# Setup block reordered: projection loop ahead of the mixing-weight and lambda arithmetic on ScalarE and VectorE, with factor loads held back and split

A Trainium2 kernel in raw Bass, reviewed for correctness before it was run.

## The reference

~~~python
import numpy as np
import jax
import jax.numpy as jnp
def _softmax(x, axis=-1):
    return jax.nn.softmax(x, axis=axis)
def _gelu(x):
    return jax.nn.gelu(x, approximate=True)
def _silu(x):
    return jax.nn.silu(x)
def _sigmoid(x):
    return jax.nn.sigmoid(x)
def _layernorm(x, axis=-1, eps=1e-05):
    m = jnp.mean(x, axis=axis, keepdims=True)
    v = jnp.var(x, axis=axis, keepdims=True)
    return (x - m) / jnp.sqrt(v + eps)
def _scatter_add(tgt, idx, src, axis=0):
    return tgt.at[idx].add(src)
def _segment_sum(src, seg, n):
    return jax.ops.segment_sum(src, seg, n)
kernel_name = 'mk_hybrid_d1_jaxref_r8_451470'
def setup_inputs(seed: int=0):
    np.random.seed(seed)
    _w = jnp.asarray
    def _L0_attn_a_setup():
        import jax, jax.numpy as jnp
        import numpy as np
        D_MODEL = 128
        NUM_HEADS = 16
        D_HEAD = D_MODEL // NUM_HEADS
        LAMBDA_INIT = 0.8
        EPS = 1e-05
        key = jax.random.key(seed)
        ks = jax.random.split(key, 10)
        B, N = (2, 256)
        def xav(k, shape):
            fan_in, fan_out = (shape[0], shape[1])
            lim = np.sqrt(6.0 / (fan_in + fan_out))
            return jax.random.uniform(k, shape, jnp.float32, -lim, lim)
        return {'X': jax.random.normal(ks[0], (B, N, D_MODEL), jnp.float32), 'Wq': xav(ks[1], (D_MODEL, 2 * D_MODEL)), 'Wk': xav(ks[2], (D_MODEL, 2 * D_MODEL)), 'Wv': xav(ks[3], (D_MODEL, 2 * D_MODEL)), 'Wo': xav(ks[4], (2 * D_MODEL, D_MODEL)), 'lambda_q1': jax.random.normal(ks[5], (NUM_HEADS, D_HEAD), jnp.float32), 'lambda_k1': jax.random.normal(ks[6], (NUM_HEADS, D_HEAD), jnp.float32), 'lambda_q2': jax.random.normal(ks[7], (NUM_HEADS, D_HEAD), jnp.float32), 'lambda_k2': jax.random.normal(ks[8], (NUM_HEADS, D_HEAD), jnp.float32), 'rms_scale': jnp.ones((2 * D_HEAD,), jnp.float32)}
    _L0_attn_a_in = _L0_attn_a_setup()
    def _L0_attn_b_setup():
        import jax, jax.numpy as jnp
        import numpy as np
        MODEL_DIM = 128
        NUM_HEADS = 16
        HEAD_DIM = MODEL_DIM // NUM_HEADS
        EPS = 1e-12
        CHUNK = 128
        def _pos_elu(t):
            return jax.nn.elu(t) + 1.0
        def _linear_attention(q, k, v):
            b, h, l, d = q.shape
            nc = l // CHUNK
            qc = jnp.moveaxis(q.reshape(b, h, nc, CHUNK, d), 2, 0)
            kc = jnp.moveaxis(k.reshape(b, h, nc, CHUNK, d), 2, 0)
            vc = jnp.moveaxis(v.reshape(b, h, nc, CHUNK, d), 2, 0)
            mask = jnp.tril(jnp.ones((CHUNK, CHUNK), dtype=q.dtype))
            def step(carry, inp):
                S, z = carry
                qb, kb, vb = inp
                scores = jnp.einsum('bhcd,bhsd->bhcs', qb, kb) * mask
                num = jnp.einsum('bhcd,bhde->bhce', qb, S) + jnp.einsum('bhcs,bhse->bhce', scores, vb)
                den = jnp.einsum('bhcd,bhd->bhc', qb, z) + scores.sum(-1)
                out = num / den[..., None] + EPS
                S = S + jnp.einsum('bhsd,bhse->bhde', kb, vb)
                z = z + kb.sum(axis=2)
                return ((S, z), out)
            S0 = jnp.zeros((b, h, d, d), dtype=q.dtype)
            z0 = jnp.zeros((b, h, d), dtype=q.dtype)
            _, outs = jax.lax.scan(step, (S0, z0), (qc, kc, vc))
            return jnp.moveaxis(outs, 0, 1).transpose(0, 3, 1, 2, 4).reshape(b, h * 0 + l // l, 0, 0) if False else outs
        key = jax.random.key(seed)
        kx, kq, kk, kv, ko = jax.random.split(key, 5)
        b, l = (4, 512)
        x = jax.random.normal(kx, (b, l, MODEL_DIM), dtype=jnp.float32)
        Wq = 0.02 * jax.random.normal(kq, (MODEL_DIM, MODEL_DIM), dtype=jnp.float32)
        Wk = 0.02 * jax.random.normal(kk, (MODEL_DIM, MODEL_DIM), dtype=jnp.float32)
        Wv = 0.02 * jax.random.normal(kv, (MODEL_DIM, MODEL_DIM), dtype=jnp.float32)
        Wo = 0.02 * jax.random.normal(ko, (MODEL_DIM, MODEL_DIM), dtype=jnp.float32)
        return {'x': x, 'Wq': Wq, 'Wk': Wk, 'Wv': Wv, 'Wo': Wo}
    _L0_attn_b_in = _L0_attn_b_setup()
    def _L0_ffn_setup():
        import jax, jax.numpy as jnp
        import numpy as np
        TOP_K = 32
        TEMPERATURE = 1.0
        PARAM_SCALE = 0.02
        def _compose_weight(logits, A, B):
            vals, idx = jax.lax.top_k(logits, TOP_K)
            w = jax.nn.softmax(vals / TEMPERATURE)
            A_sel = A[idx]
            B_sel = B[idx]
            return jnp.einsum('k,kir,kro->io', w, A_sel, B_sel)
        key = jax.random.key(seed)
        ks = jax.random.split(key, 7)
        B, S, D, F, P, R = (2, 128, 128, 512, 32, 64)
        x = jax.random.normal(ks[0], (B, S, D), dtype=jnp.float32)
        fc1_A = jax.random.normal(ks[1], (P, D, R), dtype=jnp.float32) * PARAM_SCALE
        fc1_B = jax.random.normal(ks[2], (P, R, F), dtype=jnp.float32) * PARAM_SCALE
        fc2_A = jax.random.normal(ks[3], (P, F, R), dtype=jnp.float32) * PARAM_SCALE
        fc2_B = jax.random.normal(ks[4], (P, R, D), dtype=jnp.float32) * PARAM_SCALE
        fc1_logits = jax.random.normal(ks[5], (P,), dtype=jnp.float32)
        fc2_logits = jax.random.normal(ks[6], (P,), dtype=jnp.float32)
        return {'x': x, 'fc1_A': fc1_A, 'fc1_B': fc1_B, 'fc2_A': fc2_A, 'fc2_B': fc2_B, 'fc1_logits': fc1_logits, 'fc2_logits': fc2_logits}
    _L0_ffn_in = _L0_ffn_setup()
    _d = {'L0_attn_a_X': _L0_attn_a_in['X'], 'L0_attn_a_Wq': _L0_attn_a_in['Wq'], 'L0_attn_a_Wk': _L0_attn_a_in['Wk'], 'L0_attn_a_Wv': _L0_attn_a_in['Wv'], 'L0_attn_a_Wo': _L0_attn_a_in['Wo'], 'L0_attn_a_lambda_q1': _L0_attn_a_in['lambda_q1'], 'L0_attn_a_lambda_k1': _L0_attn_a_in['lambda_k1'], 'L0_attn_a_lambda_q2': _L0_attn_a_in['lambda_q2'], 'L0_attn_a_lambda_k2': _L0_attn_a_in['lambda_k2'], 'L0_attn_a_rms_scale': _L0_attn_a_in['rms_scale'], 'L0_attn_b_Wq': _L0_attn_b_in['Wq'], 'L0_attn_b_Wk': _L0_attn_b_in['Wk'], 'L0_attn_b_Wv': _L0_attn_b_in['Wv'], 'L0_attn_b_Wo': _L0_attn_b_in['Wo'], 'L0_ffn_fc1_A': _L0_ffn_in['fc1_A'], 'L0_ffn_fc1_B': _L0_ffn_in['fc1_B'], 'L0_ffn_fc2_A': _L0_ffn_in['fc2_A'], 'L0_ffn_fc2_B': _L0_ffn_in['fc2_B'], 'L0_ffn_fc1_logits': _L0_ffn_in['fc1_logits'], 'L0_ffn_fc2_logits': _L0_ffn_in['fc2_logits']}
    _x0 = _d['L0_attn_a_X']
    _d['L0_attn_a_X'] = jax.random.normal(jax.random.fold_in(jax.random.key(seed), 1), (8, 256, 128), dtype=_x0.dtype)
    del _x0
    return _d
def reference(L0_attn_a_X, L0_attn_a_Wq, L0_attn_a_Wk, L0_attn_a_Wv, L0_attn_a_Wo, L0_attn_a_lambda_q1, L0_attn_a_lambda_k1, L0_attn_a_lambda_q2, L0_attn_a_lambda_k2, L0_attn_a_rms_scale, L0_attn_b_Wq, L0_attn_b_Wk, L0_attn_b_Wv, L0_attn_b_Wo, L0_ffn_fc1_A, L0_ffn_fc1_B, L0_ffn_fc2_A, L0_ffn_fc2_B, L0_ffn_fc1_logits, L0_ffn_fc2_logits):
    def _L0_attn_a_ref(X, Wq, Wk, Wv, Wo, lambda_q1, lambda_k1, lambda_q2, lambda_k2, rms_scale):
        import jax, jax.numpy as jnp
        import numpy as np
        D_MODEL = 128
        NUM_HEADS = 16
        D_HEAD = D_MODEL // NUM_HEADS
        LAMBDA_INIT = 0.8
        EPS = 1e-05
        B, N, _ = X.shape
        H, Dh = (NUM_HEADS, D_HEAD)
        Q = (X @ Wq).reshape(B, N, H, 2 * Dh).transpose(0, 2, 1, 3)
        K = (X @ Wk).reshape(B, N, H, 2 * Dh).transpose(0, 2, 1, 3)
        V = (X @ Wv).reshape(B, N, H, 2 * Dh).transpose(0, 2, 1, 3)
        Q1, Q2 = (Q[..., :Dh], Q[..., Dh:])
        K1, K2 = (K[..., :Dh], K[..., Dh:])
        lam = jnp.exp(jnp.sum(lambda_q1 * lambda_k1, -1)) - jnp.exp(jnp.sum(lambda_q2 * lambda_k2, -1)) + LAMBDA_INIT
        scaling = 1.0 / np.sqrt(Dh)
        causal = jnp.tril(jnp.ones((N, N), bool))
        neg_inf = jnp.float32(-jnp.inf)
        A1 = jnp.einsum('bhqd,bhkd->bhqk', Q1, K1) * scaling
        A2 = jnp.einsum('bhqd,bhkd->bhqk', Q2, K2) * scaling
        A1 = jnp.where(causal, A1, neg_inf)
        A2 = jnp.where(causal, A2, neg_inf)
        attn = jax.nn.softmax(A1, axis=-1) - lam[None, :, None, None] * jax.nn.softmax(A2, axis=-1)
        O = jnp.einsum('bhqk,bhkd->bhqd', attn, V)
        rms = jnp.sqrt(jnp.mean(O * O, axis=-1, keepdims=True) + EPS)
        O = O / rms * rms_scale
        O = O * (1.0 - LAMBDA_INIT)
        O = O.transpose(0, 2, 1, 3).reshape(B, N, H * 2 * Dh)
        return O @ Wo
    def _L0_attn_b_ref(x, Wq, Wk, Wv, Wo):
        import jax, jax.numpy as jnp
        import numpy as np
        MODEL_DIM = 128
        NUM_HEADS = 16
        HEAD_DIM = MODEL_DIM // NUM_HEADS
        EPS = 1e-12
        CHUNK = 128
        def _pos_elu(t):
            return jax.nn.elu(t) + 1.0
        def _linear_attention(q, k, v):
            b, h, l, d = q.shape
            nc = l // CHUNK
            qc = jnp.moveaxis(q.reshape(b, h, nc, CHUNK, d), 2, 0)
            kc = jnp.moveaxis(k.reshape(b, h, nc, CHUNK, d), 2, 0)
            vc = jnp.moveaxis(v.reshape(b, h, nc, CHUNK, d), 2, 0)
            mask = jnp.tril(jnp.ones((CHUNK, CHUNK), dtype=q.dtype))
            def step(carry, inp):
                S, z = carry
                qb, kb, vb = inp
                scores = jnp.einsum('bhcd,bhsd->bhcs', qb, kb) * mask
                num = jnp.einsum('bhcd,bhde->bhce', qb, S) + jnp.einsum('bhcs,bhse->bhce', scores, vb)
                den = jnp.einsum('bhcd,bhd->bhc', qb, z) + scores.sum(-1)
                out = num / den[..., None] + EPS
                S = S + jnp.einsum('bhsd,bhse->bhde', kb, vb)
                z = z + kb.sum(axis=2)
                return ((S, z), out)
            S0 = jnp.zeros((b, h, d, d), dtype=q.dtype)
            z0 = jnp.zeros((b, h, d), dtype=q.dtype)
            _, outs = jax.lax.scan(step, (S0, z0), (qc, kc, vc))
            return jnp.moveaxis(outs, 0, 1).transpose(0, 3, 1, 2, 4).reshape(b, h * 0 + l // l, 0, 0) if False else outs
        b, l, D = x.shape
        h, d = (NUM_HEADS, HEAD_DIM)
        q = (x @ Wq.T).reshape(b, l, h, d).transpose(0, 2, 1, 3)
        k = (x @ Wk.T).reshape(b, l, h, d).transpose(0, 2, 1, 3)
        v = (x @ Wv.T).reshape(b, l, h, d).transpose(0, 2, 1, 3)
        q = _pos_elu(q)
        k = _pos_elu(k)
        outs = _linear_attention(q, k, v)
        nc = l // CHUNK
        attn = outs.transpose(1, 0, 3, 2, 4).reshape(b, l, D)
        return attn @ Wo.T
    def _L0_ffn_ref(x, fc1_A, fc1_B, fc2_A, fc2_B, fc1_logits, fc2_logits):
        import jax, jax.numpy as jnp
        import numpy as np
        TOP_K = 32
        TEMPERATURE = 1.0
        PARAM_SCALE = 0.02
        def _compose_weight(logits, A, B):
            vals, idx = jax.lax.top_k(logits, TOP_K)
            w = jax.nn.softmax(vals / TEMPERATURE)
            A_sel = A[idx]
            B_sel = B[idx]
            return jnp.einsum('k,kir,kro->io', w, A_sel, B_sel)
        W1 = _compose_weight(fc1_logits, fc1_A, fc1_B)
        W2 = _compose_weight(fc2_logits, fc2_A, fc2_B)
        h = jax.nn.gelu(jnp.einsum('bsd,df->bsf', x, W1))
        return jnp.einsum('bsf,fd->bsd', h, W2)
    x = L0_attn_a_X
    x = x + _L0_attn_a_ref(_layernorm(x, axis=-1), L0_attn_a_Wq, L0_attn_a_Wk, L0_attn_a_Wv, L0_attn_a_Wo, L0_attn_a_lambda_q1, L0_attn_a_lambda_k1, L0_attn_a_lambda_q2, L0_attn_a_lambda_k2, L0_attn_a_rms_scale)
    x = x + _L0_ffn_ref(_layernorm(x, axis=-1), L0_ffn_fc1_A, L0_ffn_fc1_B, L0_ffn_fc2_A, L0_ffn_fc2_B, L0_ffn_fc1_logits, L0_ffn_fc2_logits)
    x = x + _L0_attn_b_ref(_layernorm(x, axis=-1), L0_attn_b_Wq, L0_attn_b_Wk, L0_attn_b_Wv, L0_attn_b_Wo)
    x = x + _L0_ffn_ref(_layernorm(x, axis=-1), L0_ffn_fc1_A, L0_ffn_fc1_B, L0_ffn_fc2_A, L0_ffn_fc2_B, L0_ffn_fc1_logits, L0_ffn_fc2_logits)
    return x
_drawn_inputs = setup_inputs
def setup_inputs(seed=0):
    import zlib
    import numpy as np
    out = dict(_drawn_inputs(seed))
    spreads = {'L0_attn_a_rms_scale': (1.0, 0.2)}
    factors = {'L0_attn_b_Wq': 49.958,
     'L0_attn_b_Wk': 37.628,
     'L0_attn_b_Wv': 5.54,
     'L0_attn_b_Wo': 5.47,
     'L0_ffn_fc1_A': 8.0,
     'L0_ffn_fc1_B': 8.0,
     'L0_ffn_fc2_A': 8.0,
     'L0_ffn_fc2_B': 8.0,
     'L0_ffn_fc1_logits': 8.0,
     'L0_ffn_fc2_logits': 8.0}
    for name, (base, spread) in spreads.items():
        noise = np.random.default_rng([zlib.crc32(name.encode()), seed]).standard_normal(out[name].shape)
        drawn = base * np.exp(spread * noise) if base else spread * noise
        out[name] = jnp.asarray(drawn.astype(out[name].dtype))
    for name, factor in factors.items():
        out[name] = (out[name] * factor).astype(out[name].dtype)
    return out
~~~

## The kernel before

This version passed the check below.

Parts that the change does not touch are left out, as marked.

~~~python
from contextlib import ExitStack
import numpy as np
import concourse.bass as bass
from concourse import mybir
F32 = mybir.dt.float32
BF16 = mybir.dt.bfloat16
I32 = mybir.dt.int32
ALU = mybir.AluOpType
ACT = mybir.ActivationFunctionType
AX = mybir.AxisListType.X
P = 128
SEQS, SEQ, D = 8, 256, 128
TILES = SEQS * SEQ // P
FIRST = 1
TPS = SEQ // P
HEADS, DH = 16, 8
DV = 2 * DH
MAPS = 2 * HEADS
F = 512
FCH = F // P
PRIMS, R = 32, 64
KR = PRIMS * R // P
LN_EPS = 1e-5
RMS_EPS = 1e-5
LIN_EPS = 1e-12
LAMBDA_INIT = 0.8
SCALE = float(1.0 / np.sqrt(DH))
NEG = -1e30
Q_PART = (0, 0, 1, 1, 0, 2)
K_PART = (0, 1, 0, 1, 2, 0)
TERMS = len(Q_PART)
SHIFT_ROWS = 2
SROWS = 96
XROWS = P
GMAPS = 16
GROUPS = SEQS * MAPS // GMAPS
UMAPS = 4
UNITS = SEQS * MAPS // UMAPS
UPG = GMAPS // UMAPS
UPS = MAPS // UMAPS
SLOTS = 16
BANKS_U = 3
L_SHIFT, L_EXP, L_PV, L_OT, L_VAUG = 4, 6, 7, 8, 5
L_DEN, L_DIFF, L_SQ, L_MS, L_NORM, L_OPT, L_OPROJ, L_STAT = 15, 16, 17, 18, 21, 22, 23, 23
ROOT_SEED = 0x5F3759DF
ROOT_STEPS, ROOT_FIRST = 11, 2
POINTS = 4
def live(index, count):
    return not isinstance(index, int) or 0 <= index < count
def past(value):
    return not isinstance(value, int) or value > 0
def repeat(eng, turns, turn):
    turn(0)
    with eng.Fori(1, turns) as it:
        turn(it)
def hybrid_kernel(nc, X, Wq, Wk, Wv, Wo, lq1, lk1, lq2, lk2, rms_scale, bWq, bWk, bWv, bWo,
                  fc1_A, fc1_B, fc2_A, fc2_B, fc1_logits, fc2_logits, out):
    x_tiles = X.rearrange("b (t p) d -> p (b t) d", p=P)
    out_tiles = out.rearrange("b (t p) d -> p (b t) d", p=P)
    parts_dram = nc.dram_tensor("qk_parts", (SEQS, 12, P, SEQ), BF16, kind="Internal").ap()
    with ExitStack() as ctx:
        def sb(name, shape, dt=F32):
            return ctx.enter_context(nc.sbuf_tensor(name, shape, dt))
        def sem(name):
            return ctx.enter_context(nc.semaphore(name))
        ps = ctx.enter_context(nc.psum_tensor("ps", [P, 8, 512], F32))
        xs = sb("xs", [P, TILES, D])
        moments = sb("moments", [P, TILES, 2])
        stats = sb("stats", [P, TILES, 6])
        moments_new = sb("moments_new", [P, 4, 2])
        rstd = sb("rstd", [P, TILES])
        std = sb("std", [P, TILES])
        eps = sb("eps", [P, 1])
# ... lines 74 to 85 left out
        lam_prod = sb("lam_prod", [P, 2, HEADS * DH])
        lam_sum = sb("lam_sum", [P, 2, HEADS])
        lam_exp = sb("lam_exp", [P, 2, HEADS])
        lam = sb("lam", [P, HEADS])
        logits = sb("logits", [P, 2, PRIMS])
        lg_negmax = sb("lg_negmax", [P, 2])
        lg_exp = sb("lg_exp", [P, 2, PRIMS])
        lg_sum = sb("lg_sum", [P, 2])
        lg_inv = sb("lg_inv", [P, 2])
        mix = sb("mix", [P, 2, PRIMS])
        mix_col = sb("mix_col", [P, 2, KR])
        w1 = sb("w1", [P, F])
        w2 = sb("w2", [P, FCH, D])
        values = sb("values", [P, TILES, HEADS, DV + 1])
        xn1 = sb("xn1", [P, 2, TPS, D])
        xnT1 = sb("xnT1", [P, 2, SEQ])
        qk_parts = sb("qk_parts_sb", [P, 2, 12, SEQ], BF16)
        qk_rest = sb("qk_rest", [P, 2, 2, 512])
        a1T = sb("a1T", [P, KR, P])
        a2T = sb("a2T", [P, 4, F])
        stack01 = sb("stack01", [P, 2, 2, GMAPS, SEQ], BF16)
# ... lines 107 to 118 left out
        a1, at = carve(0, (PRIMS * R,))
        b1, at = carve(at, (KR, F))
        a2, at = carve(at, (FCH, PRIMS * R))
        b2, at = carve(at, (KR, D))
        stack23, at = carve(0, (2, 2, GMAPS, SEQ), BF16)
        vaug, at = carve(at, (2, TPS, HEADS, DV + 1))
# ... lines 125 to 144 left out
        def fill_stacks(pool, slot, filled, before):
# ... lines 146 to 150 left out
            nc.gpsimd.memset(k[0:SROWS], 0.0).then_inc(filled, 1)
        x_in = [sem(f"x_in{i}") for i in range(4)]
        w_in = sem("w_in")
        tick_pool, tick_dve = sem("tick_pool"), sem("tick_dve")
        small_in = sem("small_in")
        rms_in = sem("rms_in")
        factors_in = [sem(f"factors_in{i}") for i in range(4)]
        consts = sem("consts")
        eps_done = sem("eps_done")
        stats_done = sem("stats_done")
        moments_done = sem("moments_done")
        std_done = sem("std_done")
        rstd_done = sem("rstd_done")
        xn_done = sem("xn_done")
        xT_done = sem("xT_done")
        xnT_done = sem("xnT_done")
        proj_done = sem("proj_done")
        high_done = sem("high_done")
        rest_done = sem("rest_done")
        mid_done = sem("mid_done")
        low_done = sem("low_done")
        v_done = sem("v_done")
        parts_out = [sem(f"parts_out{i}") for i in range(2)]
        stack_in = [sem(f"stack_in{i}") for i in range(4)]
        s_lg = sem("s_lg")
        s_lge = sem("s_lge")
        s_mix = sem("s_mix")
        s_lam = sem("s_lam")
        s_lame = sem("s_lame")
        wbT_ps = sem("wbT_ps")
        wbT_done = sem("wbT_done")
# ... lines 182 to 187 left out
        def load_stack(eng, g, slot):
            half = slot % 2
            seq = (g - half) // 2 if isinstance(g, int) else g
            for t in range(TERMS):
                for side, part in ((0, Q_PART[t]), (1, K_PART[t])):
                    src = parts_dram[seq, 4 * part + 2 * side + half].rearrange("(m d) t -> d m t", d=DH)
                    dst = q_stack(slot) if side == 0 else k_stack(slot)
                    eng.dma_start(dst[DH * t:DH * (t + 1)], src).then_inc(stack_in[slot], 16)
        def carry_wait(eng, tick):
            eng.sem_inc(tick, 1)
        def token_moments(dve, tick, tile, n, stats_sem, aggr_sem, k, first=0):
            if past(k):
                dve.wait_ge(aggr_sem, first + 2 * k)
            carry_wait(dve, tick)
            for t in range(n):
                last = nc.vector.bn_stats(stats[:, t, :], xs[:, tile + t, :])
            last.then_inc(stats_sem, 1)
            dve.wait_ge(stats_sem, k + 1)
# ... lines 206 to 209 left out
            dve.wait_ge(aggr_sem, first + 2 * k + 1)
            nc.vector.tensor_scalar(moments[:, bass.ds(tile, n), :], moments_new[:, 0:n, :], 1.0, None,
                                    op0=ALU.mult).then_inc(aggr_sem, 1)
        FGROUPS = 4 + KR
        with nc.Block() as block:
            @block.sync
            def _(sp):
                sp.dma_start(xs[:, 0:4, :], x_tiles[:, 0:4, :]).then_inc(x_in[0], 16)
                for i, w in enumerate((Wq, Wk, Wv)):
                    sp.dma_start(wqkv[:, i, :], w).then_inc(w_in, 16)
                for i in range(1, 4):
                    sp.dma_start(xs[:, 4 * i:4 * i + 4, :], x_tiles[:, 4 * i:4 * i + 4, :]).then_inc(x_in[i], 16)
                for i, w in enumerate((bWq, bWk, bWv, bWo)):
                    sp.dma_start(wb_raw[:, i, :], w).then_inc(small_in, 16)
# ... lines 224 to 227 left out
                for i, w in enumerate((fc1_logits, fc2_logits)):
                    sp.dma_start(logits[:, i, :], w.partition_broadcast(P)).then_inc(small_in, 16)
                for i in range(P // DV):
                    sp.dma_start(rms_col[DV * i:DV * (i + 1), :],
                                 rms_scale.rearrange("(p a) -> p a", a=1)).then_inc(rms_in, 16)
                with sp.Fori(0, SEQS // 2) as it:
                    for u in range(2):
                        sp.wait_ge(low_done, 2 * (2 * it + u) + 2)
                        sp.dma_start(parts_dram[2 * it + u].rearrange("c p t -> p c t"),
                                     qk_parts[:, u]).then_inc(parts_out[u], 16)
                for u in range(2):
                    sp.wait_ge(parts_out[u], 16 * SEQS // 2)
# ... lines 240 to 243 left out
            def _(pool):
                nc.gpsimd.memset(eps[:], LN_EPS).then_inc(eps_done, 1)
                nc.gpsimd.memset(ident[:], 0.0)
                nc.gpsimd.memset(upto[:], 1.0)
                nc.gpsimd.memset(ones[:], 1.0)
                nc.gpsimd.memset(future_bf[:], 0.0).then_inc(consts, 1)
                pool.wait_ge(consts, 1)
                nc.gpsimd.affine_select(out=ident[:], in_=ident[:], compare_op=ALU.not_equal, fill=1.0,
                                        base=0, pattern=[[-1, P]], channel_multiplier=1).then_inc(consts, 1)
                nc.gpsimd.affine_select(out=upto[:], in_=upto[:], compare_op=ALU.is_ge, fill=0.0,
                                        base=0, pattern=[[1, P]], channel_multiplier=-1).then_inc(consts, 1)
                nc.gpsimd.affine_select(out=future_bf[:], in_=future_bf[:], compare_op=ALU.is_ge, fill=NEG,
                                        base=0, pattern=[[0, UMAPS], [-1, P]],
                                        channel_multiplier=1).then_inc(consts, 1)
                pool.wait_ge(consts, 2)
                nc.gpsimd.tensor_copy(ident_bf[:], ident[:]).then_inc(consts, 1)
                nc.gpsimd.memset(values[:, :, :, DV], 1.0)
                for slot in range(2):
                    fill_stacks(pool, slot, consts, 5 + 3 * slot)
                def turn(it):
                    for u in range(2):
                        for side in range(2):
                            pool.wait_ge(mid_done, 2 * (2 * it + u) + side + 1)
                            nc.gpsimd.tensor_tensor(
                                qk_parts[:, u, 8 + 2 * side:10 + 2 * side, :].rearrange("p c t -> p (c t)"),
                                qk_rest[:, u, side, :],
                                qk_parts[:, u, 4 + 2 * side:6 + 2 * side, :].rearrange("p c t -> p (c t)"),
                                op=ALU.subtract).then_inc(low_done, 1)
                repeat(pool, SEQS // 2, turn)
            @block.scalar
            def _(act):
                act.wait_ge(w_in, 16 * 3)
                act.wait_ge(x_in[0], 16)
                act.dma_start(a1, fc1_A.rearrange("k d r -> d k r")).then_inc(factors_in[0], 16)
                act.dma_start(b1, fc1_B.rearrange("k r f -> (k r) f").rearrange("(c p) f -> p c f", p=P))\
                   .then_inc(factors_in[1], 16)
                for c in range(FCH):
                    act.dma_start(a2[:, c, :], fc2_A[:, c * P:(c + 1) * P, :].rearrange("k f r -> f k r"))\
                       .then_inc(factors_in[2], 16)
                act.dma_start(b2, fc2_B.rearrange("k r f -> (k r) f").rearrange("(c p) f -> p c f", p=P))\
                   .then_inc(factors_in[3], 16)
                act.wait_ge(eps_done, 1)
                for i in range(4):
                    c = slice(4 * i, 4 * i + 4)
                    act.wait_ge(moments_done, 4 * i + 4)
                    nc.scalar.activation(std[:, c], moments[:, c, 1], ACT.Sqrt, bias=eps[:, 0:1]).then_inc(std_done, 1)
                for i in range(2):
                    act.wait_ge(s_lg, 2)
                    nc.scalar.activation(lg_exp[:, i, :], logits[:, i, :], ACT.Exp, bias=lg_negmax[:, i:i + 1],
                                         accum_out=lg_sum[:, i:i + 1]).then_inc(s_lge, 1)
                act.wait_ge(s_lam, 2)
                nc.scalar.activation(lam_exp[:], lam_sum[:], ACT.Exp).then_inc(s_lame, 1)
                def turn(it):
                    for u in range(2):
                        b = 2 * it + u
                        act.wait_ge(xT_done, b + 1)
                        nc.scalar.copy(xnT1[:, u, :], ps[:, 4 * u, 0:SEQ]).then_inc(xnT_done, 1)
                    for u in range(2):
                        b = 2 * it + u
                        if past(it):
                            act.wait_ge(parts_out[u], 16 * it)
                        for side in range(2):
                            act.wait_ge(proj_done, 3 * b + side + 1)
                            nc.scalar.copy(
                                qk_parts[:, u, 2 * side:2 * side + 2, :].rearrange("p c t -> p (c t)"),
                                ps[:, 4 * u + 1 + side, :]).then_inc(high_done, 1)
                        act.wait_ge(proj_done, 3 * b + 3)
                        for t in range(TPS):
                            last = nc.scalar.copy(values[:, TPS * b + t, :, 0:DV],
                                                  ps[:, 4 * u + 3, t * 256:(t + 1) * 256]
                                                  .rearrange("p (h d) -> p h d", h=HEADS))
                        last.then_inc(v_done, 1)
                repeat(act, SEQS // 2, turn)
                act.wait_ge(wbT_ps, 1)
                nc.scalar.copy(wbT[:].rearrange("p a b -> p (a b)"), ps[:, 4, :]).then_inc(wbT_done, 1)
                for i in range(5, FGROUPS, 2):
                    act.wait_ge(fT_ps, i + 1)
                    if i >= 8:
                        act.wait_ge(acc_done, i - 3)
                    nc.scalar.activation(a2T[:, (i - 4) % 4, :], ps[:, i % 2, :], ACT.Copy,
                                         scale=mix_col[:, 1, i - 4:i - 3]).then_inc(fT_done_act, 1)
                act.wait_ge(acc_done, FGROUPS)
                nc.scalar.copy(w2[:].rearrange("p a b -> p (a b)"), ps[:, 3, :]).then_inc(w12_done, 1)
            @block.vector
            def _(dve):
                for t in range(TILES):
                    if t % 4 == 0:
                        dve.wait_ge(x_in[t // 4], 16)
                    nc.vector.bn_stats(stats[:, t, :], xs[:, t, :]).then_inc(stats_done, 1)
                    if t % 4 == 3:
                        for j in range(t - 3, t + 1):
                            dve.wait_ge(stats_done, t + 1)
                            nc.vector.bn_aggr(moments[:, j, :], stats[:, j, :]).then_inc(moments_done, 1)
                for i in range(4):
                    c = slice(4 * i, 4 * i + 4)
                    dve.wait_ge(std_done, i + 1)
                    nc.vector.reciprocal(rstd[:, c], std[:, c]).then_inc(rstd_done, 1)
                dve.wait_ge(small_in, 16 * 11)
                for i in range(2):
                    nc.vector.tensor_reduce(out=lg_negmax[:, i:i + 1], in_=logits[:, i, :], axis=AX, op=ALU.max,
                                            negate=True).then_inc(s_lg, 1)
                for i in range(2):
                    nc.vector.tensor_tensor(lam_prod[:, i, :], lam_in[:, 2 * i, :], lam_in[:, 2 * i + 1, :],
                                            op=ALU.mult).then_inc(s_mix, 1)
                for i in range(2):
                    dve.wait_ge(s_mix, i + 1)
                    nc.vector.tensor_reduce(out=lam_sum[:, i, :],
                                            in_=lam_prod[:, i, :].rearrange("p (h d) -> p h d", d=DH),
                                            axis=AX, op=ALU.add).then_inc(s_lam, 1)
                dve.wait_ge(s_lge, 2)
                nc.vector.reciprocal(lg_inv[:], lg_sum[:]).then_inc(s_mix, 1)
                dve.wait_ge(s_mix, 3)
                for i in range(2):
                    nc.vector.tensor_scalar(mix[:, i, :], lg_exp[:, i, :], lg_inv[:, i:i + 1], None,
                                            op0=ALU.mult).then_inc(s_mix, 1)
                dve.wait_ge(s_mix, 5)
                for k in range(2):
                    half = slice(64 * k, 64 * k + 64)
                    nc.vector.tensor_copy(mix_col[half], mix[half].rearrange("p i (c k) -> p i c k", k=2)[:, :, :, k])\
                        .then_inc(s_mix, 1)
                dve.wait_ge(s_lame, 1)
                nc.vector.scalar_tensor_tensor(out=lam[:], in0=lam_exp[:, 0, :], scalar=LAMBDA_INIT,
                                               in1=lam_exp[:, 1, :], op0=ALU.add, op1=ALU.subtract)\
                    .then_inc(s_lam, 1)
                dve.wait_ge(rms_in, 16 * P // DV)
                nc.vector.tensor_scalar(wo[:], wo_raw[:], rms_col[:, 0:1], 1.0 - LAMBDA_INIT,
                                        op0=ALU.mult, op1=ALU.mult).then_inc(wo_done, 1)
                def turn(it):
                    dve.wait_ge(rstd_done, it + 1)
                    if past(it):
                        dve.wait_ge(xT_done, 2 * it)
                    for u in range(2):
                        for t in range(TPS):
                            tile = 2 * (2 * it + u) + t
                            last = nc.vector.tensor_scalar(xn1[:, u, t, :], xs[:, tile, :],
                                                           moments[:, tile, 0:1], rstd[:, bass.ds(tile, 1)],
                                                           op0=ALU.subtract, op1=ALU.mult)
                        last.then_inc(xn_done, 1)
                    for u in range(2):
                        b = 2 * it + u
                        for side in range(2):
                            dve.wait_ge(high_done, 2 * b + side + 1)
                            if past(it):
                                dve.wait_ge(low_done, 4 * it)
                            nc.vector.tensor_tensor(
                                qk_rest[:, u, side, :], ps[:, 4 * u + 1 + side, :],
                                qk_parts[:, u, 2 * side:2 * side + 2, :].rearrange("p c t -> p (c t)"),
                                op=ALU.subtract).then_inc(rest_done, 1)
                        for side in range(2):
                            dve.wait_ge(rest_done, 2 * b + side + 1)
                            nc.vector.tensor_copy(
                                qk_parts[:, u, 4 + 2 * side:6 + 2 * side, :].rearrange("p c t -> p (c t)"),
                                qk_rest[:, u, side, :]).then_inc(mid_done, 1)
                repeat(dve, SEQS // 2, turn)
                for i in [0, 1, 2, 3] + list(range(4, FGROUPS, 2)):
                    dve.wait_ge(fT_ps, i + 1)
                    if i < 4:
                        nc.vector.tensor_tensor(
                            a1T[:, 4 * i:4 * i + 4, :], ps[:, i % 2, :].rearrange("p (c d) -> p c d", c=4),
                            mix_col[:, 0, 4 * i:4 * i + 4].unsqueeze(2).to_broadcast([P, 4, P]),
                            op=ALU.mult).then_inc(fT_done, 1)
                    else:
                        if i >= 8:
                            dve.wait_ge(acc_done, i - 3)
                        nc.vector.tensor_scalar(a2T[:, (i - 4) % 4, :], ps[:, i % 2, :],
                                                mix_col[:, 1, i - 4:i - 3], None,
                                                op0=ALU.mult).then_inc(fT_done, 1)
                dve.wait_ge(acc_done, 4)
                nc.vector.tensor_copy(w1[:], ps[:, 2, :]).then_inc(w12_done, 1)
            @block.tensor
            def _(pe):
                pe.wait_ge(consts, 5)
                pe.wait_ge(w_in, 16 * 3)
                def turn(it):
                    for u in range(2):
                        b = 2 * it + u
                        pe.wait_ge(xn_done, b + 1)
                        if past(it):
                            pe.wait_ge(xnT_done, 2 * it)
                        for t in range(TPS):
                            last = nc.tensor.transpose(ps[:, 4 * u, t * P:(t + 1) * P], xn1[:, u, t, :], ident[:])
                        last.then_inc(xT_done, 1)
                    for u in range(2):
                        b = 2 * it + u
                        pe.wait_ge(xnT_done, b + 1)
                        if past(it):
                            pe.wait_ge(rest_done, 4 * it)
                        for side in range(2):
                            for c in range(2):
                                last = nc.tensor.matmul(ps[:, 4 * u + 1 + side, c * SEQ:(c + 1) * SEQ],
                                                        wqkv[:, side, c * P:(c + 1) * P], xnT1[:, u, :],
                                                        start=True, stop=True)
                            last.then_inc(proj_done, 1)
# ... lines 437 to 442 left out
                        last.then_inc(proj_done, 1)
                repeat(pe, SEQS // 2, turn)
                pe.wait_ge(rest_done, 2 * SEQS)
                pe.wait_ge(v_done, SEQS)
                pe.wait_ge(small_in, 16 * 11)
# ... lines 448 to 454 left out
                        else:
                            pe.wait_ge(fT_done_act, (i - 2 - 5) // 2 + 1)
                    for j in range(4):
                        if i < 4:
                            c = 4 * i + j
                            src = a1[:, c * P:(c + 1) * P]
                        else:
                            src = a2[:, j, (i - 4) * P:(i - 3) * P]
                        last = nc.tensor.transpose(ps[:, i % 2, j * P:(j + 1) * P], src, ident[:])
                    last.then_inc(fT_ps, 1)
                def factor_products(i):
                    if i < 4 or i % 2 == 0:
                        pe.wait_ge(fT_done, min(i + 1, 4) + max(0, (i - 4) // 2 + 1))
                    else:
                        pe.wait_ge(fT_done_act, (i - 5) // 2 + 1)
                    for j in range(4):
                        if i < 4:
                            c = 4 * i + j
                            last = nc.tensor.matmul(ps[:, 2, :], a1T[:, c, :], b1[:, c, :],
                                                    start=(c == 0), stop=(c == KR - 1))
                        else:
                            c = i - 4
                            last = nc.tensor.matmul(ps[:, 3, j * P:(j + 1) * P], a2T[:, c % 4, j * P:(j + 1) * P],
                                                    b2[:, c, :], start=(c == 0 and j == 0),
                                                    stop=(c == KR - 1), skip_group_check=True)
                    last.then_inc(acc_done, 1)
                for i in range(FGROUPS + 2):
                    if i == 0:
                        pe.wait_ge(factors_in[0], 16)
                    if i == 2:
                        pe.wait_ge(factors_in[1], 16)
                    if i == 4:
                        pe.wait_ge(factors_in[2], 16 * FCH)
                    if i == 6:
                        pe.wait_ge(factors_in[3], 16)
                    if i < FGROUPS:
                        factor_transposes(i)
                    if i >= 2:
                        factor_products(i - 2)
        filled_23 = sem("filled_23")
        vaug_done = sem("vaug_done")
        cleared = sem("cleared")
        shift_in = [sem(f"shift_in{i}") for i in range(4)]
        scored = sem("scored")
        maxed = sem("maxed")
        maxT_done = sem("maxT_done")
        shift_hi = sem("shift_hi")
        shift_lo = sem("shift_lo")
        scoredT = sem("scoredT")
        exp_done = sem("exp_done")
        masked = sem("masked")
        pv_done = sem("pv_done")
        ot_copied = sem("ot_copied")
        ott_done = sem("ott_done")
        o_copied = sem("o_copied")
        rden_done = sem("rden_done")
        post = sem("post")
        sq_done = sem("sq_done")
        ms_raw = sem("ms_raw")
        ms_done = sem("ms_done")
        normed = sem("normed")
# ... lines 516 to 522 left out
        S_BANK, T_BANK, O_BANK, OT_BANK, M_BANK = 0, 2, 4, 6, 7
# ... lines 524 to 541 left out
        with nc.Block() as block:
# ... lines 543 to 562 left out
            def _(pool):
# ... lines 564 to 567 left out
                def emit(it, j):
# ... lines 569 to 582 left out
                    if (j - L_DEN) % UPS == 0 and live(b, SEQS):
# ... lines 584 to 590 left out
                        nc.gpsimd.tensor_tensor(rden2, rden.rearrange("p t (h c) -> p t h c", c=2)[:, :, :, 1],
                                                lam[:].unsqueeze(1).to_broadcast([P, TPS, HEADS]),
                                                op=ALU.mult).then_inc(post, 1)
                        nc.gpsimd.tensor_tensor(o1.rearrange("p t h d -> p (t h) d"), num[:, :, 0, 0:DV],
                                                inv[:, :, 0:1].to_broadcast([P, TPS * HEADS, DV]),
                                                op=ALU.mult).then_inc(post, 1)
                    b = seq(it, j, L_DIFF)
                    if (j - L_DIFF) % UPS == 0 and live(b, SEQS):
# ... lines 599 to 601 left out
                        nc.gpsimd.tensor_tensor(
                            o2.rearrange("p t h d -> p (t h) d"), num[:, :, 1, 0:DV],
                            rden2.rearrange("p t h -> p (t h)").unsqueeze(2).to_broadcast([P, TPS * HEADS, DV]),
                            op=ALU.mult).then_inc(post, 1)
                        pool.wait_ge(post, FIRST + 4 * b + 3)
                        nc.gpsimd.tensor_tensor(o1, o1, o2, op=ALU.subtract).then_inc(post, 1)
                    b = seq(it, j, L_SQ)
                    if (j - L_SQ) % UPS == 0 and live(b, SEQS):
                        pool.wait_ge(post, FIRST + 4 * b + 4)
                        if past(b):
                            pool.wait_ge(ms_raw, FIRST + b)
                        nc.gpsimd.tensor_tensor(osq, o1, o1, op=ALU.mult).then_inc(sq_done, 1)
                    b = seq(it, j, L_NORM)
                    if (j - L_NORM) % UPS == 0 and live(b, SEQS):
# ... lines 616 to 618 left out
                        nc.gpsimd.tensor_tensor(
                            o_n.rearrange("p t h d -> p (t h) d"), o1.rearrange("p t h d -> p (t h) d"),
                            mrms.unsqueeze(2).to_broadcast([P, TPS * HEADS, DV]),
                            op=ALU.mult).then_inc(normed, 1)
                turns(pool, emit)
            @block.scalar
            def _(act):
                def emit(it, j):
                    n = unit(it, j, L_EXP)
                    if live(n, UNITS):
# ... lines 629 to 631 left out
                        for s in range(BANKS_U):
                            act.wait_ge(scoredT, BANKS_U * n + s + 1)
                            bank = T_BANK + (j - L_EXP + s) % 2
                            nc.scalar.activation(probs[:, r, s, :], ps[:, bank, :], ACT.Exp,
                                                 scale=SCALE).then_inc(exp_done, 1)
                            g = group(it, j, L_SHIFT)
# ... lines 638 to 650 left out
                    if (j - L_VAUG) % UPS == 0 and live(b, SEQS):
                        if past(b - 1):
                            act.wait_ge(pv_done, UPS * (b - 1))
                        nc.scalar.copy(vaug[:, (j - L_VAUG) // UPS % 2].rearrange("p t h d -> p t (h d)"),
                                       values[:, bass.ds(TPS * b, TPS), :, :].rearrange("p t h d -> p t (h d)"))\
                            .then_inc(vaug_done, 1)
                    b = seq(it, j, L_OPT)
# ... lines 658 to 670 left out
            def _(dve):
# ... lines 672 to 674 left out
                def root_step(it, j, point):
                    for step in range(ROOT_STEPS):
# ... lines 677 to 682 left out
                        if step == 0:
                            dve.wait_ge(ms_done, b + 1)
                            nc.vector.tensor_scalar(root_half, msum, -0.5, None, op0=ALU.mult)
                            last = nc.vector.tensor_scalar(root_tmp.bitcast(I32), msum.bitcast(I32), 1, None,
                                                           op0=ALU.logical_shift_right)
                        elif step == 1:
                            if past(b):
                                dve.wait_ge(normed, FIRST + b)
                            last = nc.vector.tensor_scalar(mrms.bitcast(I32), root_tmp.bitcast(I32), -1.0,
                                                           float(ROOT_SEED), op0=ALU.mult, op1=ALU.add)
                        elif (step - ROOT_FIRST) % 3 == 0:
                            last = nc.vector.tensor_tensor(root_tmp, mrms, mrms, op=ALU.mult)
                        elif (step - ROOT_FIRST) % 3 == 1:
                            last = nc.vector.tensor_tensor(root_tmp, root_tmp, root_half, op=ALU.mult)
                        else:
                            last = nc.vector.scalar_tensor_tensor(out=mrms, in0=root_tmp, scalar=1.5, in1=mrms,
                                                                  op0=ALU.add, op1=ALU.mult)
                        last.then_inc(root, 1)
                def emit(it, j):
# ... lines 702 to 719 left out
                    if (j - L_SHIFT) % UPG == 0 and live(g, GROUPS):
                        k = (j - L_SHIFT) // UPG
                        dve.wait_ge(shift_hi, g + 1)
                        nc.vector.scalar_tensor_tensor(
                            out=shift[:, k % 2, 1, :], in0=ps[0:GMAPS, M_BANK, 0:SEQ], scalar=-1.0,
                            in1=shift[:, k % 2, 0, :], op0=ALU.mult, op1=ALU.subtract).then_inc(shift_lo, 1)
                    n = unit(it, j, L_OT)
                    if live(n, UNITS):
# ... lines 728 to 740 left out
                    if (j - L_MS) % UPS == 0 and live(b, SEQS):
# ... lines 742 to 746 left out
                        dve.wait_ge(ms_raw, FIRST + b + 1)
                        nc.vector.tensor_scalar(msum, msum, 1.0 / DV, RMS_EPS, op0=ALU.mult,
                                                op1=ALU.add).then_inc(ms_done, 1)
                    root_step(it, j, POINTS - 1)
# ... lines 751 to 881 left out
        def feed_forward(tag, store):
            BT = 4
            BLOCKS = TILES // BT
# ... lines 885 to 893 left out
            with nc.Block() as block:
                @block.vector
                def _(dve):
                    dve.wait_ge(f_std, 1)
                    nc.vector.reciprocal(rstd[:], std[:]).then_inc(f_rstd, 1)
                    dve.wait_ge(f_rstd, 1)
                    def turn(it):
                        if past(it):
                            dve.wait_ge(f_xT, 2 * it)
# ... lines 903 to 919 left out
                def _(act):
                    nc.scalar.activation(std[:], moments[:, :, 1], ACT.Sqrt, bias=eps[:, 0:1]).then_inc(f_std, 1)
                    def turn(it):
                        for u in range(2):
                            act.wait_ge(f_xT, 2 * it + u + 1)
# ... lines 925 to 935 left out
                def _(pe):
                    def turn(it):
                        for u in range(2):
                            pe.wait_ge(f_xn, 2 * it + u + 1)
# ... lines 940 to 972 left out
        def linear_attend():
            E1 = DH + 1
            EG = 3
# ... lines 976 to 988 left out
            L = {k: sem(f"l_{k}") for k in names}
            MID, BACK = 2, 3
# ... lines 991 to 998 left out
            with nc.Block() as block:
# ... lines 1000 to 1034 left out
                def _(act):
                    nc.scalar.activation(std[:], moments[:, :, 1], ACT.Sqrt, bias=eps[:, 0:1]).then_inc(L["std"], 1)
                    def emit(it, u):
                        b = 2 * it + u
# ... lines 1039 to 1059 left out
                def _(dve):
                    dve.wait_ge(L["std"], 1)
                    nc.vector.reciprocal(rstd[:], std[:]).then_inc(L["rstd"], 1)
                    dve.wait_ge(L["rstd"], 1)
                    def emit(it, u):
                        b = 2 * it + u
# ... lines 1066 to 1075 left out
                        if live(b, SEQS):
                            for t in range(TPS):
                                qb = phi[:, u, t, 0:D].unsqueeze(1).to_broadcast([P, EG, D])
                                for e in range(EG):
# ... lines 1080 to 1083 left out
                                    nc.vector.tensor_tensor(
                                        prod[:, t, EG * e:EG * e + EG, :],
                                        ps[:, 3 + (2 * EG * u + i) % 4, 0:EG * D].rearrange("p (e d) -> p e d", e=EG),
                                        qb, op=ALU.mult).then_inc(L["prod"], 1)
                            for t in range(TPS):
                                dve.wait_ge(L["prod"], 2 * EG * b + EG * (t + 1))
# ... lines 1090 to 1172 left out
_INS = ['L0_attn_a_X', 'L0_attn_a_Wq', 'L0_attn_a_Wk', 'L0_attn_a_Wv', 'L0_attn_a_Wo',
# ... lines 1174 to 1177 left out
_OUTS = [((SEQS, SEQ, D), 'float32')]
def kernel(**inputs):
# ... lines 1180 to 1185 left out
    for name in _INS:
        a = _np.ascontiguousarray(inputs[name])
        arrays[f"in_{name}_dram"] = a
        args.append(nc.dram_tensor(f"in_{name}_dram", a.shape, _mybir.dt.from_np(a.dtype), kind="ExternalInput").ap())
    for i, (shape, dtype) in enumerate(_OUTS):
        dt = _mybir.dt.from_np(_np.dtype(dtype))
        args.append(nc.dram_tensor(f"out_{i}_dram", shape, dt, kind="ExternalOutput").ap())
# ... lines 1193 to 1196 left out
~~~

## The change

The sequence-projection loop is the long part of the first block, so it should start as soon as tokens are normalised. The change moves the softmax of the two logit vectors, the lambda terms and the scaling of `Wo` behind that loop on ScalarE and VectorE, since only the factor products and the later blocks need them. The factor loads now wait until all of X has arrived, so they do not compete with it. The load of `b1` is cut into four DMAs that count on one semaphore.

~~~diff
--- before.py
+++ after.py
@@ -272,12 +272,13 @@
                 repeat(pool, SEQS // 2, turn)
             @block.scalar
             def _(act):
                 act.wait_ge(w_in, 16 * 3)
-                act.wait_ge(x_in[0], 16)
+                act.wait_ge(x_in[3], 16)
                 act.dma_start(a1, fc1_A.rearrange("k d r -> d k r")).then_inc(factors_in[0], 16)
-                act.dma_start(b1, fc1_B.rearrange("k r f -> (k r) f").rearrange("(c p) f -> p c f", p=P))\
-                   .then_inc(factors_in[1], 16)
+                for c in range(0, KR, 4):
+                    act.dma_start(b1[:, c:c + 4], fc1_B.rearrange("k r f -> (k r) f")
+                                  .rearrange("(c p) f -> p c f", p=P)[:, c:c + 4]).then_inc(factors_in[1], 16)
                 for c in range(FCH):
                     act.dma_start(a2[:, c, :], fc2_A[:, c * P:(c + 1) * P, :].rearrange("k f r -> f k r"))\
                        .then_inc(factors_in[2], 16)
                 act.dma_start(b2, fc2_B.rearrange("k r f -> (k r) f").rearrange("(c p) f -> p c f", p=P))\
@@ -286,14 +287,8 @@
                 for i in range(4):
                     c = slice(4 * i, 4 * i + 4)
                     act.wait_ge(moments_done, 4 * i + 4)
                     nc.scalar.activation(std[:, c], moments[:, c, 1], ACT.Sqrt, bias=eps[:, 0:1]).then_inc(std_done, 1)
-                for i in range(2):
-                    act.wait_ge(s_lg, 2)
-                    nc.scalar.activation(lg_exp[:, i, :], logits[:, i, :], ACT.Exp, bias=lg_negmax[:, i:i + 1],
-                                         accum_out=lg_sum[:, i:i + 1]).then_inc(s_lge, 1)
-                act.wait_ge(s_lam, 2)
-                nc.scalar.activation(lam_exp[:], lam_sum[:], ACT.Exp).then_inc(s_lame, 1)
                 def turn(it):
                     for u in range(2):
                         b = 2 * it + u
                         act.wait_ge(xT_done, b + 1)
@@ -313,8 +308,14 @@
                                                   ps[:, 4 * u + 3, t * 256:(t + 1) * 256]
                                                   .rearrange("p (h d) -> p h d", h=HEADS))
                         last.then_inc(v_done, 1)
                 repeat(act, SEQS // 2, turn)
+                for i in range(2):
+                    act.wait_ge(s_lg, 2)
+                    nc.scalar.activation(lg_exp[:, i, :], logits[:, i, :], ACT.Exp, bias=lg_negmax[:, i:i + 1],
+                                         accum_out=lg_sum[:, i:i + 1]).then_inc(s_lge, 1)
+                act.wait_ge(s_lam, 2)
+                nc.scalar.activation(lam_exp[:], lam_sum[:], ACT.Exp).then_inc(s_lame, 1)
                 act.wait_ge(wbT_ps, 1)
                 nc.scalar.copy(wbT[:].rearrange("p a b -> p (a b)"), ps[:, 4, :]).then_inc(wbT_done, 1)
                 for i in range(5, FGROUPS, 2):
                     act.wait_ge(fT_ps, i + 1)
@@ -337,8 +338,35 @@
                 for i in range(4):
                     c = slice(4 * i, 4 * i + 4)
                     dve.wait_ge(std_done, i + 1)
                     nc.vector.reciprocal(rstd[:, c], std[:, c]).then_inc(rstd_done, 1)
+                def turn(it):
+                    dve.wait_ge(rstd_done, it + 1)
+                    if past(it):
+                        dve.wait_ge(xT_done, 2 * it)
+                    for u in range(2):
+                        for t in range(TPS):
+                            tile = 2 * (2 * it + u) + t
+                            last = nc.vector.tensor_scalar(xn1[:, u, t, :], xs[:, tile, :],
+                                                           moments[:, tile, 0:1], rstd[:, bass.ds(tile, 1)],
+                                                           op0=ALU.subtract, op1=ALU.mult)
+                        last.then_inc(xn_done, 1)
+                    for u in range(2):
+                        b = 2 * it + u
+                        for side in range(2):
+                            dve.wait_ge(high_done, 2 * b + side + 1)
+                            if past(it):
+                                dve.wait_ge(low_done, 4 * it)
+                            nc.vector.tensor_tensor(
+                                qk_rest[:, u, side, :], ps[:, 4 * u + 1 + side, :],
+                                qk_parts[:, u, 2 * side:2 * side + 2, :].rearrange("p c t -> p (c t)"),
+                                op=ALU.subtract).then_inc(rest_done, 1)
+                        for side in range(2):
+                            dve.wait_ge(rest_done, 2 * b + side + 1)
+                            nc.vector.tensor_copy(
+                                qk_parts[:, u, 4 + 2 * side:6 + 2 * side, :].rearrange("p c t -> p (c t)"),
+                                qk_rest[:, u, side, :]).then_inc(mid_done, 1)
+                repeat(dve, SEQS // 2, turn)
                 dve.wait_ge(small_in, 16 * 11)
                 for i in range(2):
                     nc.vector.tensor_reduce(out=lg_negmax[:, i:i + 1], in_=logits[:, i, :], axis=AX, op=ALU.max,
                                             negate=True).then_inc(s_lg, 1)
@@ -367,35 +395,8 @@
                     .then_inc(s_lam, 1)
                 dve.wait_ge(rms_in, 16 * P // DV)
                 nc.vector.tensor_scalar(wo[:], wo_raw[:], rms_col[:, 0:1], 1.0 - LAMBDA_INIT,
                                         op0=ALU.mult, op1=ALU.mult).then_inc(wo_done, 1)
-                def turn(it):
-                    dve.wait_ge(rstd_done, it + 1)
-                    if past(it):
-                        dve.wait_ge(xT_done, 2 * it)
-                    for u in range(2):
-                        for t in range(TPS):
-                            tile = 2 * (2 * it + u) + t
-                            last = nc.vector.tensor_scalar(xn1[:, u, t, :], xs[:, tile, :],
-                                                           moments[:, tile, 0:1], rstd[:, bass.ds(tile, 1)],
-                                                           op0=ALU.subtract, op1=ALU.mult)
-                        last.then_inc(xn_done, 1)
-                    for u in range(2):
-                        b = 2 * it + u
-                        for side in range(2):
-                            dve.wait_ge(high_done, 2 * b + side + 1)
-                            if past(it):
-                                dve.wait_ge(low_done, 4 * it)
-                            nc.vector.tensor_tensor(
-                                qk_rest[:, u, side, :], ps[:, 4 * u + 1 + side, :],
-                                qk_parts[:, u, 2 * side:2 * side + 2, :].rearrange("p c t -> p (c t)"),
-                                op=ALU.subtract).then_inc(rest_done, 1)
-                        for side in range(2):
-                            dve.wait_ge(rest_done, 2 * b + side + 1)
-                            nc.vector.tensor_copy(
-                                qk_parts[:, u, 4 + 2 * side:6 + 2 * side, :].rearrange("p c t -> p (c t)"),
-                                qk_rest[:, u, side, :]).then_inc(mid_done, 1)
-                repeat(dve, SEQS // 2, turn)
                 for i in [0, 1, 2, 3] + list(range(4, FGROUPS, 2)):
                     dve.wait_ge(fT_ps, i + 1)
                     if i < 4:
                         nc.vector.tensor_tensor(
@@ -481,9 +482,9 @@
                 for i in range(FGROUPS + 2):
                     if i == 0:
                         pe.wait_ge(factors_in[0], 16)
                     if i == 2:
-                        pe.wait_ge(factors_in[1], 16)
+                        pe.wait_ge(factors_in[1], 16 * KR // 4)
                     if i == 4:
                         pe.wait_ge(factors_in[2], 16 * FCH)
                     if i == 6:
                         pe.wait_ge(factors_in[3], 16)
~~~

## The check

The check is the build for the chip, then a run in the instruction-level simulator with its race detector on. The run must end, and the outputs must be finite and agree with the reference within bounds. The ways it can end:

A. it passes
B. a data race: two accesses to the same memory (SBUF, PSUM or DRAM) that nothing orders, a PSUM bank conflict among them
C. a semaphore race: a wait that different increments can meet, or an increment or clear that is not ordered with a wait and can change what the wait sees
D. deadlock or hang: instructions wait on each other for ever, whether the build finds the cycle, the simulator stops, or the run times out
E. NaN or inf turns up in an output or on the way
F. wrong values: finite, but they differ from the reference by more than the check allows
G. a read of memory that was never written or still holds another tile's data, or an access out of bounds
H. the build refuses the kernel: no space, an operand or instruction that the hardware rules do not allow, or a check of the builder such as low-precision accumulation
I. the chip stops the program with an error

## The review, before the run

**Split `b1` load.** KR = 32·64/128 = 16, so `range(0, KR, 4)` issues four DMAs of 16 each, 64 in all. TensorE waits for `16 * KR // 4` = 64, the full count, so no partial count is ever trusted. The slices `[:, c:c + 4]` tile the 16 chunks on both sides. Safe.

**`x_in[3]` wait on ScalarE.** SP issues all X loads without waiting for ScalarE, so there is no cycle. ScalarE does not read `xs`; the wait only delays the factor DMAs and what stands behind them on ScalarE.

**Progress.** After its loop VectorE waits for `small_in` 176 and raises `s_lg` to 2 and `s_lam` to 2. ScalarE, also past its loop, answers with `s_lge` 2 and `s_lame` 1. TensorE needs only `rest_done` 16, `v_done` 8, `small_in` and the factor loads to reach the first factor transposes. No engine waits on a later step of another in a ring.

**Moved loop.** `rstd_done` is still waited at `it + 1`, and the moments are covered through `moments_done`, then `std_done`. `xn1`, `qk_rest` and `qk_parts` keep their `xT_done`, `rest_done` and `low_done` waits. PSUM banks 0 to 4 are released by `rest_done` and `v_done` as before.

**Moved ScalarE activations.** `lg_sum` and `lg_exp` reach VectorE through `s_lge`, and `lam_exp` through `s_lame`. The third `s_lam` increment comes only after `s_lame`, so it cannot meet ScalarE's wait early. Numerics are unchanged.

**`mix_col`: least trust.** VectorE writes it with two `tensor_copy` instructions that raise `s_mix` to 6 and 7. The last wait on that semaphore is `dve.wait_ge(s_mix, 5)`, before those copies, so nothing waits for 7. VectorE itself reads the buffer in the factor loop, as `mix_col[:, 0, 4 * i:4 * i + 4]`.

In the old order the projection loop stood between write and read. A later VectorE instruction raised `xn_done`, TensorE answered with `xT_done`, ScalarE with `high_done`, and VectorE waited on `high_done`. That round trip proved the copies complete.

In the new order what follows the copies is:
- `dve.wait_ge(s_lame, 1)`: ScalarE's exp needed only `s_lam` 2, raised before the copies.
- The `lam` instruction.
- `dve.wait_ge(rms_in, ...)`: a DMA from SP with no link to the copies.
- The `wo` instruction.
- `dve.wait_ge(fT_ps, 1)`: TensorE's transposes of `a1`, which need `factors_in[0]`, `small_in` and earlier loop signals.

None of these is downstream of the copies. For i = 0 and i = 1 the read of `mix_col` therefore has only program order behind it. From i = 2 it is covered: TensorE waits for `fT_done` 1 before that transpose group, and `fT_done` follows the copies in VectorE's queue. ScalarE's reads at i = 5 and later are covered the same way.

Program order is not enough by this kernel's own practice. It waits on `rest_done`, `rstd_done`, `s_mix` and `ms_done` before VectorE reads what VectorE wrote. The Trainium skill's page "VectorE: DVE Perf Modes" says the drain between operations does not make a same-engine read-after-write safe without a semaphore. It also measured that one intervening operation removes the stale read on silicon. Here `lam` and `wo` intervene, so the values would probably be right, but a detector that follows semaphores has no edge. `dve.wait_ge(s_mix, 7)` before the factor loop would close it.

The main doubt is whether the detector accepts distance in one queue as order.

A 15%, B 77%, C 2%, D 2%, E 1%, F 1%, G 1%, H 1%, I 0%

Forecast: B.

## The result

The version failed with a data race.

~~~text
RaceCondition: Single-core race (core 0)
READ(mix_col) without proper synchronization with prior op WRITE(mix_col) which is DVE instruction #94, but this READ is only synchronized with DVE instructions through #93.
Prior Instruction I-572 : DVE TensorCopy wait:S[s_mix]>=5 out=[dt.float32@mix_col_set:[[32, 64], [1, 32]]] in=[dt.float32@mix_set:[[64, 64], [2, 32]]]  update:S[s_mix]++1
Current Instruction I-579 : DVE TensorTensor wait:S[fT_ps]>=1 out=[dt.float32@a1T_set:[[2048, 128], [1, 512]]] in=[dt.float32@ps_set:[[4096, 128], [1, 512]], dt.float32@mix_col_set:[[32, 128], [1, 4], [0, 128]]] op=AluOpType.mult  update:S[fT_done]++1
~~~

## The repair

A later version passed the same check. Against the failing version:

~~~diff
--- before.py
+++ after.py
@@ -311,18 +311,19 @@
                 repeat(act, SEQS // 2, turn)
                 for i in range(2):
                     act.wait_ge(s_lg, 2)
                     nc.scalar.activation(lg_exp[:, i, :], logits[:, i, :], ACT.Exp, bias=lg_negmax[:, i:i + 1],
                                          accum_out=lg_sum[:, i:i + 1]).then_inc(s_lge, 1)
                 act.wait_ge(s_lam, 2)
                 nc.scalar.activation(lam_exp[:], lam_sum[:], ACT.Exp).then_inc(s_lame, 1)
                 act.wait_ge(wbT_ps, 1)
                 nc.scalar.copy(wbT[:].rearrange("p a b -> p (a b)"), ps[:, 4, :]).then_inc(wbT_done, 1)
+                act.wait_ge(s_mix, 7)
                 for i in range(5, FGROUPS, 2):
                     act.wait_ge(fT_ps, i + 1)
                     if i >= 8:
                         act.wait_ge(acc_done, i - 3)
                     nc.scalar.activation(a2T[:, (i - 4) % 4, :], ps[:, i % 2, :], ACT.Copy,
                                          scale=mix_col[:, 1, i - 4:i - 3]).then_inc(fT_done_act, 1)
                 act.wait_ge(acc_done, FGROUPS)
                 nc.scalar.copy(w2[:].rearrange("p a b -> p (a b)"), ps[:, 3, :]).then_inc(w12_done, 1)
             @block.vector
@@ -390,18 +391,19 @@
                     nc.vector.tensor_copy(mix_col[half], mix[half].rearrange("p i (c k) -> p i c k", k=2)[:, :, :, k])\
                         .then_inc(s_mix, 1)
                 dve.wait_ge(s_lame, 1)
                 nc.vector.scalar_tensor_tensor(out=lam[:], in0=lam_exp[:, 0, :], scalar=LAMBDA_INIT,
                                                in1=lam_exp[:, 1, :], op0=ALU.add, op1=ALU.subtract)\
                     .then_inc(s_lam, 1)
                 dve.wait_ge(rms_in, 16 * P // DV)
                 nc.vector.tensor_scalar(wo[:], wo_raw[:], rms_col[:, 0:1], 1.0 - LAMBDA_INIT,
                                         op0=ALU.mult, op1=ALU.mult).then_inc(wo_done, 1)
+                dve.wait_ge(s_mix, 7)
                 for i in [0, 1, 2, 3] + list(range(4, FGROUPS, 2)):
                     dve.wait_ge(fT_ps, i + 1)
                     if i < 4:
                         nc.vector.tensor_tensor(
                             a1T[:, 4 * i:4 * i + 4, :], ps[:, i % 2, :].rearrange("p (c d) -> p c d", c=4),
                             mix_col[:, 0, 4 * i:4 * i + 4].unsqueeze(2).to_broadcast([P, 4, P]),
                             op=ALU.mult).then_inc(fT_done, 1)
                     else:
                         if i >= 8:
~~~

## Which parts matter

Each of these was run through the same check:

- only the part of the repair at lines 320 to 320 (from `for i in range(5, FGROUPS, 2):`) of the failing version: failed with a data race, as before
- only the part of the repair at lines 399 to 399 (from `for i in [0, 1, 2, 3] + list(range(4, FGROUPS, 2)):`) of the failing version: passed the check

## Why

**The fault.** `mix_col` is written by two VectorE copies, one for each half of the partitions. They follow `dve.wait_ge(s_mix, 5)`, and each raises `s_mix` by one, to 6 and then 7. In the failing version no line shown waits for 6 or 7. VectorE reads the buffer itself in the factor loop, as `mix_col[:, 0, 4 * i:4 * i + 4]`.

**The numbers in the message.** Count the VectorE instructions in executed order:
- There are 16 `bn_stats`, 16 `bn_aggr` and 4 reciprocals, which makes 36.
- The projection loop runs `turn(0)` plus trips 1 to 3. Each turn has 4 normalisations, 4 subtractions and 4 copies, so four turns bring the count to 84.
- The `lg_negmax` pair, the `lam_prod` pair and the `lam_sum` pair bring it to 90. `lg_inv` is 91, and the `mix` pair is 92 and 93.

The copy with k = 0 is therefore #94, the write the tool names. It carries `wait:S[s_mix]>=5` because that wait stands directly before the copy loop. Semaphore value 5 proves completion through the second `mix` instruction, which is #93. That is the "only synchronized with DVE instructions through #93" of the message. The reader waits for `fT_ps` 1, so it is the trip i = 0 of the factor loop.

**Why nothing later supplied the edge.**
- `dve.wait_ge(s_lame, 1)` follows a ScalarE exp that needs nothing from VectorE later than `s_lam` 2, which VectorE raised before the copies.
- The `rms_in` wait is for DMAs that SP issues early in its stream.
- `fT_ps` 1 comes from TensorE. In the lines shown it depends on factor loads, small loads and projection signals, and all of these precede the copies in VectorE's new order or have no link to them.

**Why the old order passed.** The projection loop stood between the copies and the read. Inside it VectorE waited on its own later increments, as in `dve.wait_ge(rest_done, 2 * b + side + 1)`, and on `high_done`, which lies downstream of `xn_done`. Those waits proved the earlier copies complete. Moving the loop ahead of the copies took the accidental edge away.

**The repair.** The line that removes the fault is `dve.wait_ge(s_mix, 7)` before VectorE's factor loop. The increments are 2 from `lam_prod`, 1 from `lg_inv`, 2 from `mix` and 2 from the copies, so 7 is reached only when both halves of `mix_col` are written. This is a true completion wait, not a way round the check. Alone it passed.

The line `act.wait_ge(s_mix, 7)` on ScalarE alone failed as before, because it orders nothing for VectorE's own read. It is not needed. ScalarE first reads `mix_col` at i = 5, after `fT_ps` 6. TensorE reaches that group only after `factor_products(0)` has waited for `fT_done` 1, which a VectorE instruction later than the copies raises.

The split of the `b1` load, its count `16 * KR // 4` and the `x_in[3]` wait have nothing to do with the race.

**Not settled.** The tool stopped at the first report, so no run shows whether the read at i = 1 would also have been reported. By the lines shown it has no edge either. Some of TensorE's waits in `factor_transposes` are left out. A wait for `s_mix` 7 placed directly after the copies should serve as well, but that was not run.

## On a chip

Probably no harm on a chip with this layout. The second copy, `lam` and `wo` stand between the first write and the read, the Trainium skill's page "VectorE: DVE Perf Modes" measured that one intervening VectorE operation removes the stale read, and by its model the `lam` instruction is held until both copies finish, since its inputs start in another quadrant than the second copy's. The same page says the drain alone does not make a same-engine read-after-write safe, and no chip run is shown.

## The review in hindsight

The review named the buffer, the mechanism and the letter. The step that decided it was counting `s_mix` to 7, seeing that the last wait stops at 5, and then asking of each later wait whether it lies downstream of the copies. Treating the moved loop as a former source of ordering, not only as moved work, is what exposed the loss. Its doubt, whether the detector takes distance in one queue as order, is closed by the message: it does not. Its proposed line is the one that passed alone, and its claim that ScalarE's reads were already covered agrees with the part runs.

One step cannot be checked from the lines printed. "From i = 2 it is covered: TensorE waits for `fT_done` 1 before that transpose group" rests on waits in lines left out. The lines shown prove coverage only from i = 3, because `factor_products(0)` runs after `factor_transposes(2)`. Nothing in the forecast depended on it.

## What to carry to other kernels

When a loop is moved past other work on the same engine, list every buffer written before its old place and read after it, and check that each still has a wait or an explicit drain that proves the write complete. A loop full of waits can order buffers it never touches. Compare the last increment of each semaphore with the highest value anyone waits for: an increment nobody waits for marks a write that may rest on accident. Program order on VectorE, even with other instructions between, did not count as order for this detector.
